# A change to a kernel

A Trainium2 kernel in raw Bass. Each change is traced through the code before it is run; then its result is given, and at the end why.

## The inputs

From the reference program:

~~~python
kernel_name = 'mk_perceiver_d4_seqx_r4_dc8f76'
~~~

The reference program's inputs, by name, type and shape:

~~~text
x: float32 [32, 64, 256]
ctx_1024: float32 [32, 256, 256]
mask_Bx1x1xS2_fk0: float32 [32, 1, 1, 256]
L0_xattn_Wq: float32 [256, 256]
L0_xattn_bq: float32 [256]
L0_xattn_Wk: float32 [256, 256]
L0_xattn_bk: float32 [256]
L0_xattn_Wv: float32 [256, 256]
L0_xattn_bv: float32 [256]
L0_xattn_Wo: float32 [256, 256]
L0_xattn_bo: float32 [256]
L0_attn_gamma: float32 [256]
L0_attn_beta: float32 [256]
L0_attn_Wqkv: float32 [256, 768]
L0_attn_Wout: float32 [256, 256]
L0_ffn_gW1: float32 [256, 256]
L0_ffn_gb1: float32 [256]
L0_ffn_gW2: float32 [8, 256]
L0_ffn_gb2: float32 [8]
L0_ffn_eW1: float32 [8, 1024, 256]
L0_ffn_eb1: float32 [8, 1024]
L0_ffn_eW2: float32 [8, 256, 1024]
L0_ffn_eb2: float32 [8, 256]
L1_xattn_ln_l_w: float32 [256]
L1_xattn_ln_l_b: float32 [256]
L1_xattn_ln_c_w: float32 [256]
L1_xattn_ln_c_b: float32 [256]
L1_xattn_Wq: float32 [256, 1024]
L1_xattn_Wkv: float32 [256, 2048]
L1_xattn_Wo: float32 [1024, 256]
L1_xattn_bo: float32 [256]
L1_attn_wq: float32 [256, 256]
L1_attn_wk: float32 [256, 256]
L1_attn_wv: float32 [256, 256]
L1_attn_wo: float32 [256, 256]
L1_attn_gn_w: float32 [256]
L1_attn_gn_b: float32 [256]
L1_ffn_Wg: float32 [256, 8]
L1_ffn_W_in: float32 [8, 256, 1024]
L1_ffn_W_out: float32 [8, 512, 256]
L2_attn_Wqkv: float32 [768, 256]
L2_attn_bqkv: float32 [768]
L2_attn_Wo: float32 [256, 256]
L2_attn_bo: float32 [256]
L2_attn_wq: float32 [16]
L2_attn_wk: float32 [16]
L2_ffn_tile_sigs: float32 [8, 32]
L2_ffn_W: float32 [8, 256, 256]
L2_ffn_b: float32 [8, 256]
L3_xattn_Wq: float32 [256, 256]
L3_xattn_bq: float32 [256]
L3_xattn_Wk: float32 [256, 256]
L3_xattn_bk: float32 [256]
L3_xattn_Wv: float32 [256, 256]
L3_xattn_bv: float32 [256]
L3_xattn_Wo: float32 [256, 256]
L3_xattn_bo: float32 [256]
L3_attn_W_zf: float32 [256, 128]
L3_attn_b_zf: float32 [128]
L3_attn_W_hf: float32 [256, 128]
L3_attn_b_hf: float32 [128]
L3_attn_W_zs: float32 [256, 128]
L3_attn_b_zs: float32 [128]
L3_attn_W_hs: float32 [256, 128]
L3_attn_b_hs: float32 [128]
L3_attn_W_g: float32 [256, 256]
L3_attn_b_g: float32 [256]
L3_ffn_w_gate: int32 [768, 256]
L3_ffn_w_up: int32 [768, 256]
L3_ffn_w_down: int32 [256, 768]
~~~

## The kernel

This version passes the check below. Parts that the changes do not touch are left out, as marked.

~~~python
import math
from contextlib import ExitStack, contextmanager
import concourse.bass as bass
from concourse import mybir
ALU = mybir.AluOpType
ACT = mybir.ActivationFunctionType
F32 = mybir.dt.float32
I32 = mybir.dt.int32
R32 = mybir.dt.float32r
AX_X = mybir.AxisListType.X
P = 128
BATCH = 32
SEQ = 64
DIM = 256
KC = DIM // P
TOKENS = BATCH * SEQ
# ... lines 17 to 30 left out
        def sb(name, shape, dt=F32):
            return ctx.enter_context(nc.sbuf_tensor(unique(name), shape, dt))
        def ps(name, shape, dt=F32):
            return ctx.enter_context(nc.psum_tensor(unique(name), shape, dt))
        def sem(name):
            s = nc.alloc_semaphore(unique(name))
            sems.append(s)
            return s
# ... lines 39 to 42 left out
    def __init__(self, eng, sem, base=0):
        self.eng, self.sem, self.base, self.n = eng, sem, base, 0
# ... lines 45 to 48 left out
def three_passes(nc, dst, lhs, rhs, start, stop):
    nc.tensor.matmul(dst, lhs[0], rhs[1], start=start, stop=False)
    nc.tensor.matmul(dst, lhs[1], rhs[0], start=False, stop=False)
    return nc.tensor.matmul(dst, lhs[0], rhs[0], start=False, stop=stop)
# ... lines 53 to 62 left out
        def sb(name, shape, dt=F32):
            return ctx.enter_context(nc.sbuf_tensor(unique(name), shape, dt))
        def sem(name):
            s = nc.alloc_semaphore(unique(name))
            kept.append(s)
            return s
# ... lines 69 to 71 left out
        self.w, self.bias = w, bias
        self.W, self.B = sb("pj_w", [P, KC, chunks * P]), sb("pj_b", [P, chunks])
        self.s_w, self.s_b = sem("pj_w_loaded"), sem("pj_bias_loaded")
# ... lines 75 to 80 left out
    def __init__(self, sb, sem, d, ctxT, wkv=None, bk=None, bv=None, ctx=None, wo=None, bo=None):
# ... lines 82 to 86 left out
        self.s_w, self.s_set, self.s_const = sem("weights_loaded"), sem("zeros_set"), sem("constants_ready")
# ... lines 88 to 154 left out
        self.WH, self.WL = sb("cc_wkv_high", [P, KC, 2 * self.INNER], R32), sb("cc_wkv_low", [P, KC, 2 * self.INNER], R32)
# ... lines 156 to 164 left out
        self.s_col, self.s_wh, self.s_wl = sem("columns_loaded"), sem("w_high_ready"), sem("w_low_ready")
# ... lines 166 to 227 left out
        self.W, self.WO = sb("la_wqkv", [P, KC, 3 * DIM]), sb("la_wout", [P, KC, DIM])
        self.SH, self.H8 = sb("la_same_head", [P, P]), sb("la_heads", [P, 8])
        self.s_w = sem("weights_loaded")
# ... lines 231 to 241 left out
        self.s_w = sem("weights_loaded")
# ... lines 243 to 248 left out
class PositionWeights:
    E, DFF = 8, 1024
# ... lines 251 to 282 left out
        self.w, self.W, self.s_w = w, sb("vt_w", [P, KC, DIM]), sem("weights_loaded")
# ... lines 284 to 291 left out
        self.s_w = sem("weights_loaded")
# ... lines 293 to 303 left out
        self.W, self.B, self.WQK = sb("nh_w", [P, KC, 3 * DIM]), sb("nh_bias_rows", [P, 3 * DIM]), sb("nh_rms_weights", [P, 2])
        self.s_w = sem("weights_loaded")
# ... lines 306 to 314 left out
        self.s_w = sem("weights_loaded")
# ... lines 316 to 324 left out
        self.W, self.s_w = sb("te_w", [P, self.E, KC, DIM]), sem("weights_loaded")
# ... lines 326 to 331 left out
        self.W, self.WG = sb("gr_w", [P, KC, 4 * P]), sb("gr_wg", [P, KC, DIM])
        self.B, self.BG = sb("gr_b", [P, 4]), sb("gr_bg", [P, 2])
        self.s_w = sem("weights_loaded")
# ... lines 335 to 340 left out
class QuantisedWeights:
    HID = 768
# ... lines 343 to 346 left out
        self.W = [sb("sw_w", [P, KC, self.HID]) for _ in range(2)]
        self.WD = sb("sw_down", [P, self.HID // P, DIM])
        self.s_w, self.s_f = [sem(f"weights{n}_loaded") for n in range(3)], sem("weights_scaled")
# ... lines 350 to 355 left out
        for n, (src, dst) in enumerate(((self.WI[0], self.W[0]), (self.WI[1], self.W[1]), (self.WDI, self.WD))):
# ... lines 357 to 364 left out
        self.WG, self.OR, self.BE = sb("rt_w", [P, KC, E]), sb("rt_order", [P, E]), sb("rt_before", [P, P])
# ... lines 366 to 403 left out
def layernorm_transposed(nc, X, XNT, ident, ST, twice=False, affine=None, residual=False, rows=None, by_position=False, fresh=False,
                         loads=(), prepare=None, logits=None):
    NU = TILES // 2
    with stage(nc) as (sb, ps, sem):
# ... lines 408 to 411 left out
        left, std2, rstd2, scale = sb("ln_var_left", [P, TILES]), sb("ln_std2", [P, TILES]), sb("ln_rstd2", [P, TILES]), sb("ln_scale", [P, TILES])
# ... lines 413 to 420 left out
        by = scale if twice else rstd
        with nc.Block() as block:
# ... lines 423 to 487 left out
            def _(act):
# ... lines 489 to 500 left out
                for u in range(NU):
# ... lines 502 to 504 left out
                    if affine:
                        for c in range(KC):
                            last = nc.scalar.activation(XNT[:, c, cols], got[:, c].rearrange("p k n -> p (k n)"), ACT.Identity,
                                                        bias=col[:, 1, c:c + 1], scale=col[:, 0, c:c + 1])
# ... lines 509 to 514 left out
def project_transposed(nc, XNT, dst, held, chunks, aside=None):
    TC = 512
    NT = TOKENS // TC
    with stage(nc) as (sb, ps, sem):
        W, B, s_w, s_b = held.W, held.B, held.s_w, held.s_b
        bias = held.bias
# ... lines 521 to 524 left out
        s_wh, s_wl, s_xh, s_xl = (sem("pj_w_high_ready"), sem("pj_w_low_ready"), sem("pj_x_high_ready"), sem("pj_x_low_ready"))
        jobs = [(t, m) for t in range(NT) for m in range(chunks)]
        with nc.Block() as block:
# ... lines 528 to 536 left out
            def _(act):
                def high_weights(m):
                    cols = slice(m * P, (m + 1) * P)
                    nc.scalar.copy(WS[0][:, :, cols], W[:, :, cols]).then_inc(s_wh, 1)
                def high_input(t):
                    if t >= 2:
                        act.wait_ge(s_mm, (t - 1) * chunks)
                    for c in range(KC):
                        nc.scalar.copy(XS[0][:, c, t % 2, :], XNT[:, c, t * TC:(t + 1) * TC]).then_inc(s_xh, 1)
# ... lines 546 to 569 left out
            def _(dve):
                def low_weights(m):
                    cols = slice(m * P, (m + 1) * P)
                    dve.wait_ge(s_wh, m + 1)
                    nc.vector.tensor_tensor(WS[1][:, :, cols], W[:, :, cols], WS[0][:, :, cols].bitcast(F32), ALU.subtract).then_inc(s_wl, 1)
                def low_input(t):
                    for c in range(KC):
                        dve.wait_ge(s_xh, KC * t + c + 1)
                        nc.vector.tensor_tensor(XS[1][:, c, t % 2, :], XNT[:, c, t * TC:(t + 1) * TC],
                                                XS[0][:, c, t % 2, :].bitcast(F32), ALU.subtract).then_inc(s_xl, 1)
# ... lines 580 to 600 left out
def cross_attention(nc, X, ST, QT, ident, ones, held, mask=None):
    OWN = held.OWN
    NB = BATCH
# ... lines 604 to 614 left out
    with stage(nc) as (sb, ps, sem):
# ... lines 616 to 628 left out
        if OWN:
            WH, WL, CH, CL, WO, BO, BK, BVS = held.WH, held.WL, held.CH, held.CL, held.WO, held.BO, held.BK, held.BVS
            s_wl, s_ch, s_cl = held.s_wl, held.s_ch, held.s_cl
# ... lines 632 to 646 left out
        s_w, s_set, s_const, s_ct = held.s_w, held.s_set, held.s_const, held.s_ct
# ... lines 648 to 656 left out
        with nc.Block() as block:
# ... lines 658 to 846 left out
            def _(act):
                def exponentiate(b, n):
                    act.wait_ge(s_mx, 2 * b + n + 1)
                    for a in range(4):
                        p = 4 * n + a
                        last = nc.scalar.activation(PR[b % 2][:, p, :], psS[:, p // 2, (p % 2) * NKEY:(p % 2 + 1) * NKEY], ACT.Exp,
                                                    bias=nmax[b % 2][:, p:p + 1], accum_out=sums[b % 2][:, p:p + 1])
# ... lines 854 to 958 left out
def clipped_cross_attention(nc, X, ST, XNT, QT, ident, ones, held, clip):
    NB, M, D = BATCH, 8, 64
# ... lines 961 to 977 left out
    with stage(nc) as (sb, ps, sem):
        WH, WL, COL = held.WH, held.WL, held.COL
# ... lines 980 to 982 left out
        CH = [sb("cc_ctxT_high", [P, KC, NKEY], R32) for _ in range(2)]
        CL = [sb("cc_ctxT_low", [P, KC, NKEY], R32) for _ in range(2)]
# ... lines 985 to 989 left out
        BO = AQ[0:1, 0:4, :].rearrange("p m d -> p (m d)")
# ... lines 991 to 998 left out
        s_wl, s_col, s_w = held.s_wl, held.s_col, sem("weights_loaded")
# ... lines 1000 to 1003 left out
        s_s, s_e, s_p = sem("scores_ready"), sem("exponentials_ready"), sem("probs_clipped")
# ... lines 1005 to 1010 left out
        with nc.Block() as block:
# ... lines 1012 to 1154 left out
            def _(act):
                def context(b):
# ... lines 1157 to 1159 left out
                    for c in range(KC):
                        last = nc.scalar.activation(CT[:, c, :], psC[1 if b == 1 else 0][:, c * NKEY:(c + 1) * NKEY], ACT.Identity,
                                                    bias=COL[:, 1, c:c + 1], scale=COL[:, 0, c:c + 1])
# ... lines 1163 to 1263 left out
def linear_attention(nc, X, ST, XNT, ident, held):
# ... lines 1265 to 1267 left out
    with stage(nc) as (sb, ps, sem):
        W, WO, SH, H8, s_w = held.W, held.WO, held.SH, held.H8, held.s_w
# ... lines 1270 to 1283 left out
        s_p, s_low, s_ex, s_fk = sem("qkv_projected"), sem("below_zero_ready"), sem("exp_ready"), sem("key_features_ready")
# ... lines 1285 to 1434 left out
def mixed_experts(nc, X, XNT, ident, ones, held, held_by_position):
    E, DFF, TC = 8, 1024, 512
    NT = TOKENS // TC
    with ExitStack() as outer:
# ... lines 1439 to 1442 left out
        with stage(nc) as (sb, ps, sem):
# ... lines 1444 to 1450 left out
            psH = [ps("mg_psh", [P, 512]) for _ in range(2)]
            psG = ps("mg_psg", [P, 512])
            s_h, s_r, s_p = sem("hidden_projected"), sem("hidden_ready"), sem("batch_sums_ready")
            s_m, s_g, s_o = sem("mean_ready"), sem("gates_projected"), sem("gates_spread")
# ... lines 1455 to 1507 left out
def position_experts(nc, X, XNT, ident, held, GB, GR):
    E, DFF = 8, 1024
# ... lines 1510 to 1795 left out
def route_tokens(nc, XN, ones, held):
    E, CAP = held.E, held.CAP
    CHOICES = 2 * TILES
    QT = CAP // P
    SLOTS = E * QT
    G, SLOT, TOKN, xrows, results = held.G, held.SLOT, held.TOKN, held.xrows, held.results
    WI, WO, WIS, WOS = held.WI, held.WO, held.WIS, held.WOS
    s_ih, s_il, s_oh, s_ol = held.s_ih, held.s_il, held.s_oh, held.s_ol
    with stage(nc) as (sb, ps, sem):
        OR, BE, BASE, SPARE, psL, s_c0 = held.OR, held.BE, held.BASE, held.SPARE, held.psL, held.s_c
        Z = sb("rt_zeros", [P, 8, DIM])
# ... lines 1807 to 1821 left out
        B = sb("rt_choice_by_slot_tile", [P, CHOICES, 2, SLOTS], R32)
# ... lines 1823 to 1827 left out
        s_z, s_x, s_q, s_io, s_ct = sem("zeros_set"), sem("rows_stored"), sem("results_zeroed"), sem("counting_summed"), sem("counting_ready")
# ... lines 1829 to 1831 left out
        with nc.Block() as block:
            @block.sync
            def _(sp):
# ... lines 1835 to 1838 left out
                for r in range(0, CHOICES * P, ZR):
                    sp.dma_start(results[r:r + ZR].rearrange("(a p) n -> p a n", p=P), Z[:, :, :]).then_inc(s_q, 16)
# ... lines 1841 to 1846 left out
            def _(pool):
                nc.gpsimd.memset(Z[:, :, :], 0.0).then_inc(s_z, 1)
# ... lines 1849 to 1866 left out
            def _(act):
                act.wait_ge(s_io, 1)
                nc.scalar.copy(IOTA[:, :], psN[:, 0:P]).then_inc(s_ct, 1)
                act.wait_ge(s_mx, 1)
                nc.scalar.activation(PRB[:, :, :], L[:, :, :], ACT.Exp).then_inc(s_e, 1)
                for c in range(KC):
                    act.wait_ge(held.s_wi, 16)
                    nc.scalar.copy(WIS[0][0][:, c, :], WI[:, c, :]).then_inc(s_ih, 1)
                act.wait_ge(held.s_wo, 16)
                nc.scalar.copy(WOS[0][0][:, :, :], WO[:, :, :]).then_inc(s_oh, 1)
                act.wait_ge(s_eq, 1)
                nc.scalar.activation(B[:, :, 0, :], EQ[:, :, :], ACT.Copy, scale=LANE[:, 0:1]).then_inc(s_b, 1)
            @block.vector
            def _(dve):
# ... lines 1881 to 1884 left out
                nc.vector.tensor_tensor(L[:, :, :], PL, m[:, :].unsqueeze(2).broadcast_to(S), ALU.subtract).then_inc(s_mx, 1)
# ... lines 1886 to 1896 left out
                nc.vector.tensor_tensor(WOS[0][1][:, :, :], WO[:, :, :], WOS[0][0][:, :, :].bitcast(F32), ALU.subtract).then_inc(s_ol, 1)
# ... lines 1898 to 1936 left out
                for c in range(KC):
                    dve.wait_ge(s_ih, c + 1)
                    nc.vector.tensor_tensor(WIS[0][1][:, c, :], WI[:, c, :], WIS[0][0][:, c, :].bitcast(F32), ALU.subtract).then_inc(s_il, 1)
# ... lines 1940 to 1956 left out
def routed_experts(nc, X, ST, XNT, XN, ident, held):
    E, F, CAP = held.E, held.F, held.CAP
    NF = F // P
    CHOICES = 2 * TILES
# ... lines 1961 to 1964 left out
    WI, WO, WIS, WOS = held.WI, held.WO, held.WIS, held.WOS
    s_r, s_ih, s_il, s_oh, s_ol = held.s_r, held.s_ih, held.s_il, held.s_oh, held.s_ol
    with stage(nc) as (sb, ps, sem):
# ... lines 1968 to 1975 left out
        psG = [ps("re_psg", [P, 512]) for _ in range(2)]
        psD = [ps("re_psd", [P, 512]) for _ in range(2)]
        s_xh, s_hf, s_hh = sem("rowsT_high_ready"), sem("hidden_product_ready"), sem("hidden_high_ready")
        s_st = [sem(f"results{u}_scattered") for u in range(2)]
        s_fl, s_xt, s_up, s_ge = sem("rows_flipped"), sem("rowsT_ready"), sem("up_projected"), sem("gelu_ready")
        s_h, s_dn, s_yr = sem("hidden_ready"), sem("down_projected"), sem("result_ready")
        GROUPS = 8
        TG = TILES // GROUPS
        s_g, s_x = [sem(f"choices{g}_loaded") for g in range(GROUPS)], sem("x_updated")
# ... lines 1985 to 1999 left out
        with nc.Block() as block:
            @block.sync
            def _(sp):
# ... lines 2003 to 2009 left out
                for g in range(GROUPS):
                    for k in range(2):
                        r = (k * TILES + g * TG) * P
                        sp.dma_start(YG[k][:, g * TG:(g + 1) * TG, :], results[r:r + TG * P].rearrange("(t p) n -> p t n", p=P)).then_inc(s_g[g], 16)
# ... lines 2014 to 2026 left out
            def _(pe):
# ... lines 2028 to 2036 left out
                def up(e):
# ... lines 2038 to 2040 left out
                    for k in range(NU):
# ... lines 2042 to 2044 left out
                        for dst, off in ((psA, 0), (psG, F)):
                            for c in range(KC):
                                cols, rows = slice(off + f * P, off + (f + 1) * P), slice(h * HALF, (h + 1) * HALF)
                                last = three_passes(nc, dst[k % 2][:, 0:HALF], [w[:, c, cols] for w in WIS[u]],
                                                    [x[:, c, rows] for x in XT[u]], c == 0, c == KC - 1)
                        last.then_inc(s_up, 1)
                def down(e, j):
                    u, n = e % 2, e * QT + j
                    if j == 0:
                        pe.wait_ge(s_ol, e + 1)
                        pe.wait_ge(s_h, e * NU + NU)
                    if n >= 2:
                        pe.wait_ge(s_yr, n - 1)
                    for f in range(NF):
                        last = three_passes(nc, psD[n % 2][:, 0:DIM], [h[:, f, j * P:(j + 1) * P] for h in HT[u]],
# ... lines 2060 to 2069 left out
            def _(act):
                def exchange(e, done):
# ... lines 2072 to 2075 left out
                    for j in range(QT):
                        n = e * QT + j
                        act.wait_ge(s_fl, n + 1)
                        nc.scalar.copy(XT[e % 2][0][:, :, j * P:(j + 1) * P], psF[n % 2][:, :, :]).then_inc(s_xh, 1)
                def high_hidden(e, k):
                    f, h = k // 2, k % 2
                    act.wait_ge(s_hf, e * NU + k + 1)
                    nc.scalar.copy(HT[e % 2][0][:, f, h * HALF:(h + 1) * HALF], HF[k % 2][:, :]).then_inc(s_hh, 1)
                def high_in(e, c):
# ... lines 2085 to 2087 left out
                    nc.scalar.copy(WIS[e % 2][0][:, c, :], WI[:, c, :]).then_inc(s_ih, 1)
                def high_out(e):
# ... lines 2090 to 2092 left out
                    nc.scalar.copy(WOS[e % 2][0][:, :, :], WO[:, :, :]).then_inc(s_oh, 1)
                def gelu(e):
                    for k in range(NU):
# ... lines 2096 to 2099 left out
                        if k:
                            high_hidden(e, k - 1)
                        split_weights(e, k, high_in, high_out)
                    high_hidden(e, NU - 1)
                in_order(gelu, exchange)
            @block.vector
            def _(dve):
                def low_hidden(e, k):
                    f, h = k // 2, k % 2
                    dve.wait_ge(s_hh, e * NU + k + 1)
                    cols = slice(h * HALF, (h + 1) * HALF)
                    nc.vector.tensor_tensor(HT[e % 2][1][:, f, cols], HF[k % 2][:, :], HT[e % 2][0][:, f, cols].bitcast(F32),
                                            ALU.subtract).then_inc(s_h, 1)
                def low_in(e, c):
                    dve.wait_ge(s_ih, e * KC + c + 1)
                    nc.vector.tensor_tensor(WIS[e % 2][1][:, c, :], WI[:, c, :], WIS[e % 2][0][:, c, :].bitcast(F32), ALU.subtract).then_inc(s_il, 1)
                def low_out(e):
                    dve.wait_ge(s_oh, e + 1)
                    nc.vector.tensor_tensor(WOS[e % 2][1][:, :, :], WO[:, :, :], WOS[e % 2][0][:, :, :].bitcast(F32), ALU.subtract).then_inc(s_ol, 1)
                def hidden(e):
                    if e >= 2:
                        dve.wait_ge(s_dn, (e - 1) * QT)
                    for k in range(NU):
                        dve.wait_ge(s_ge, e * NU + k + 1)
                        if e * NU + k >= 2:
                            dve.wait_ge(s_h, e * NU + k - 1)
                        nc.vector.tensor_tensor(HF[k % 2][:, :], psG[k % 2][:, 0:HALF], GE[k % 2][:, :], ALU.mult).then_inc(s_hf, 1)
                        if k:
                            low_hidden(e, k - 1)
                        split_weights(e, k, low_in, low_out)
                    low_hidden(e, NU - 1)
# ... lines 2131 to 2142 left out
                def low_rows(e, j):
                    n = e * QT + j
                    dve.wait_ge(s_xh, n + 1)
                    cols = slice(j * P, (j + 1) * P)
                    nc.vector.tensor_tensor(XT[e % 2][1][:, :, cols], psF[n % 2][:, :, :],
                                            XT[e % 2][0][:, :, cols].bitcast(F32), ALU.subtract).then_inc(s_xt, 1)
                in_order(hidden, exchange)
                for g in range(GROUPS):
                    dve.wait_ge(s_g[g], 32)
# ... lines 2152 to 2163 left out
def values_by_token(nc, XNT, VA, held):
    with stage(nc) as (sb, ps, sem):
        W, s_w = held.W, held.s_w
        out = [ps("vt_ps", [P, 512]) for _ in range(4)]
        s_mm, s_st, s_zero = sem("multiplied"), sem("stored"), sem("zeros_set")
        with nc.Block() as block:
# ... lines 2170 to 2174 left out
            def _(pe):
                pe.wait_ge(s_w, 16)
                for t in range(TILES):
                    if t >= 4:
                        pe.wait_ge(s_st, t - 3)
                    for c in range(KC):
                        last = nc.tensor.matmul(out[t % 4][:, 0:DIM], XNT[:, c, t * P:(t + 1) * P], W[:, c, :],
# ... lines 2182 to 2189 left out
def normed_heads(nc, XNT, QKT, VA, ident, held):
    with stage(nc) as (sb, ps, sem):
        W, B, WQK, s_w = held.W, held.B, held.WQK, held.s_w
# ... lines 2193 to 2198 left out
        s_one, s_p, s_b, s_v, s_sq, s_r = (sem("ones_set"), sem("projected"), sem("qk_ready"),
# ... lines 2200 to 2202 left out
        with nc.Block() as block:
# ... lines 2204 to 2208 left out
            def _(pe):
                pe.wait_ge(s_w, 48)
                for t in range(TILES):
                    if t >= 2:
                        pe.wait_ge(s_v, t - 1)
                    for dst, lo, hi in ((psQ[t % 2][:, :], 0, 2 * DIM), (psV[t % 2][:, 0:DIM], 2 * DIM, 3 * DIM)):
                        for c in range(KC):
                            last = nc.tensor.matmul(dst, XNT[:, c, t * P:(t + 1) * P], W[:, c, lo:hi], start=(c == 0),
                                                    stop=(c == KC - 1))
                    last.then_inc(s_p, 1)
# ... lines 2219 to 2226 left out
            def _(act):
# ... lines 2228 to 2236 left out
                with act.Fori(0, TILES // 2) as i:
                    for u in range(2):
                        act.wait_ge(s_f, i * 2 + (u + 1))
                        for m in range(2):
                            last = nc.scalar.activation(QKT[:, 2 * m:2 * m + 2, bass.ds(i * 2 * P + u * P, P)],
                                                        psF[u][:, 2 * m:2 * m + 2, :], ACT.Copy, scale=WQK[:, m:m + 1])
                        last.then_inc(s_out, 1)
            @block.vector
            def _(dve):
# ... lines 2246 to 2252 left out
                with dve.Fori(0, TILES // 2) as i:
                    for u in range(2):
                        dve.wait_ge(s_p, i * 2 + (u + 1))
                        nc.vector.tensor_tensor(RAW[:, i * 2 + u, :], psQ[u][:, :], B[:, 0:2 * DIM], ALU.add).then_inc(s_b, 1)
                        nc.vector.tensor_tensor(VA[:, i * 2 + u, :, 0:4:3, :], psV[u][:, 0:DIM].rearrange("p (a h d) -> p a h d", a=8, h=2),
                                                B[:, 2 * DIM:3 * DIM].rearrange("p (a h d) -> p a h d", a=8, h=2), ALU.add).then_inc(s_v, 1)
# ... lines 2259 to 2271 left out
def softmax_attention(nc, X, ST, QKT, VA, ident, held):
    NR = 4
    with stage(nc) as (sb, ps, sem):
        WO, BO, H8, s_w = held.WO, held.BO, held.H8, held.s_w
# ... lines 2276 to 2291 left out
        s_mx, s_mv, s_e, s_sum, s_ri, s_p = (sem("max_ready"), sem("scores_moved"), sem("exponentials_ready"), sem("sums_ready"),
# ... lines 2293 to 2295 left out
        with nc.Block() as block:
            @block.gpsimd
            def _(pool):
# ... lines 2299 to 2306 left out
                def normalise(i):
# ... lines 2308 to 2310 left out
                    nc.gpsimd.tensor_tensor(PR[i % 2][:, :, :], EX[i % 2][:, :, :],
                                            rinv[i % 2][:, :].unsqueeze(2).broadcast_to([P, 16, SEQ]), ALU.mult).then_inc(s_p, 1)
# ... lines 2313 to 2324 left out
            def _(pe):
# ... lines 2326 to 2338 left out
                def flip(i, n):
                    pe.wait_ge(s_p, i + 1)
# ... lines 2341 to 2381 left out
            def _(act):
                def exponentiate(i):
                    act.wait_ge(s_mv, i + 1)
                    if i >= 2:
                        act.wait_ge(s_p, i - 1)
                    nc.scalar.activation(EX[i % 2][:, :, :].rearrange("p a k -> p (a k)"), SC[:, :, :].rearrange("p a k -> p (a k)"),
                                         ACT.Exp).then_inc(s_e, 1)
                def turned(i):
                    act.wait_ge(s_t, 2 * i + 1)
                    nc.scalar.copy(PT[i % 2][:, 0:4, :], psT[0][:, :, :]).then_inc(s_ta, 1)
                def attended(i):
                    act.wait_ge(s_o, i + 1)
                    for b in range(2):
                        last = nc.scalar.copy(AT[i % 2][:, :, b * SEQ:(b + 1) * SEQ], psO[b][:, 0:P].rearrange("p (g q) -> p g q", g=KC))
# ... lines 2396 to 2405 left out
            def _(dve):
                def take(i):
# ... lines 2408 to 2413 left out
                    nc.vector.tensor_tensor(SC[:, :, :].rearrange("p (r a) k -> p r a k", r=NR), four,
                                            most[:, :].rearrange("p (r a) -> p r a", r=NR).unsqueeze(3).broadcast_to([P, NR, 4, SEQ]),
                                            ALU.subtract).then_inc(s_mv, 1)
                def add_up(i):
# ... lines 2418 to 2420 left out
                    if i >= 2:
                        dve.wait_ge(s_p, i - 1)
# ... lines 2423 to 2449 left out
def retention_attention(nc, X, ST, QKT, VA, held):
    NR = 4
    with stage(nc) as (sb, ps, sem):
        WO, H8, DEC, SH, GN, s_w = held.WO, held.H8, held.DEC, held.SH, held.GN, held.s_w
# ... lines 2454 to 2462 left out
        rstd, scale = sb("rn_rstds", [P, 2, KC]), sb("rn_scales", [P, 2, KC])
# ... lines 2464 to 2474 left out
        with nc.Block() as block:
# ... lines 2476 to 2543 left out
            def _(act):
# ... lines 2545 to 2552 left out
                def result(i):
# ... lines 2554 to 2556 left out
                    for b in range(2):
                        for g in range(KC):
                            last = nc.scalar.activation(AT[i % 2][:, g, b * SEQ:(b + 1) * SEQ], C[i % 2][:, b, g, :], ACT.Identity,
                                                        bias=GN[:, 1, g:g + 1], scale=scale[:, b, g:g + 1])
# ... lines 2561 to 2571 left out
            def _(dve):
# ... lines 2573 to 2585 left out
                def center(i):
# ... lines 2587 to 2591 left out
                    nc.vector.tensor_tensor(C[i % 2][:, :, :, :], O, mean[:, :, :].unsqueeze(3).broadcast_to([P, 2, KC, SEQ]),
                                            ALU.subtract).then_inc(s_c, 1)
# ... lines 2594 to 2603 left out
                def scales(i):
# ... lines 2605 to 2609 left out
                    nc.vector.tensor_tensor(scale[:, :, :], rstd[:, :, :], GN[:, 0, :].unsqueeze(1).broadcast_to([P, 2, KC]),
# ... lines 2611 to 2641 left out
def choose_tiles(nc, X, ident, ones, WHICH, BT, d):
    E = 8
    with stage(nc) as (sb, ps, sem):
        B = sb("ct_b", [E, DIM])
# ... lines 2646 to 2653 left out
        top, scr, which = sb("ct_top", [P, 1]), sb("ct_scratch", [P, 1]), sb("ct_which", [P, 1])
        OHT = sb("ct_onehotT", [E, P])
        psS, psT, psB = ps("ct_pss", [P, 512]), ps("ct_pst", [P, 512]), ps("ct_psb", [P, KC, SEQ])
        s_in, s_one, s_w, s_sn, s_sc, s_d, s_oh, s_t, s_oht, s_b = (
            sem("x_loaded"), sem("ones_set"), sem("small_loaded"), sem("signs_ready"), sem("scores_ready"), sem("dve_step"),
            sem("onehot_ready"), sem("onehot_flipped"), sem("onehotT_ready"), sem("biases_picked"))
        with nc.Block() as block:
            @block.sync
            def _(sp):
# ... lines 2663 to 2665 left out
                sp.dma_start(B[:, :], d["L2_ffn_b"]).then_inc(s_w, 16)
# ... lines 2667 to 2674 left out
            def _(pe):
# ... lines 2676 to 2682 left out
                for c in range(KC):
                    last = nc.tensor.matmul(psB[:, c, :], B[:, c * P:(c + 1) * P], OHT[:, 0:SEQ], start=True, stop=True)
                last.then_inc(s_b, 1)
            @block.vector
            def _(dve):
# ... lines 2688 to 2691 left out
                nc.vector.tensor_tensor(SN[:, :], SN[:, :], lt[:, :], ALU.subtract).then_inc(s_sn, 1)
# ... lines 2693 to 2703 left out
def tiled_experts(nc, X, XNT, ident, WHICH, BT, held):
    E, GS, RING = 8, 4, 4
    NJ = SEQ // (2 * GS)
    with stage(nc) as (sb, ps, sem):
        W, s_w = held.W, held.s_w
# ... lines 2709 to 2717 left out
        def pick(eng, copy, j, qs, done):
# ... lines 2719 to 2721 left out
            for k in range(2):
                for q in qs:
# ... lines 2724 to 2726 left out
                    last = copy(WS[:, g % RING, q:q + 1, :, :].rearrange("p a c n -> p a (c n)"),
                                W[:, bass.ds(e, 1), :, :].rearrange("p a c n -> p a (c n)"))
            last.then_inc(done, 1)
        with nc.Block() as block:
# ... lines 2731 to 2777 left out
            def _(act):
                def take(j):
                    act.wait_ge(s_y, j + 1)
                    if j >= 2:
                        act.wait_ge(s_f, j - 1)
                    nc.scalar.copy(Y[j % 2][:, :, :], psY[j % 2][:, :, :]).then_inc(s_ye, 1)
                pick(act, nc.scalar.copy, 0, (2,), s_wa)
                pick(act, nc.scalar.copy, 1, (2,), s_wa)
                for j in range(NJ):
                    take(j)
                    if j + 2 < NJ:
                        pick(act, nc.scalar.copy, j + 2, (2,), s_wa)
            @block.vector
            def _(dve):
                def by_token(j):
                    dve.wait_ge(s_f, j + 1)
                    s = slice(2 * j * GS, 2 * (j + 1) * GS)
                    nc.vector.tensor_tensor(YT[:, :, :, s].rearrange("p c b s -> p c s b"),
                                            psF[j % 2][:, :, :, :].rearrange("p c k (q b) -> p c (k q) b", b=BATCH),
                                            BT[:, :, s].unsqueeze(3).broadcast_to([P, KC, 2 * GS, BATCH]), ALU.add).then_inc(s_fe, 1)
                pick(dve, nc.vector.tensor_copy, 0, (0, 1), s_wd)
                pick(dve, nc.vector.tensor_copy, 1, (0, 1), s_wd)
                for j in range(NJ):
                    if j + 2 < NJ:
                        pick(dve, nc.vector.tensor_copy, j + 2, (0, 1), s_wd)
                    by_token(j)
                for u in range(TILES // 2):
                    dve.wait_ge(s_t, u + 1)
                    x = X[:, 2 * u:2 * u + 2, :]
                    nc.vector.tensor_tensor(x, psX[u % 2][:, :, :], x, ALU.add).then_inc(s_x, 1)
def gated_recurrence(nc, X, ST, XNT, ident, held, aside):
    TC = 512
    NT = TOKENS // TC
    with stage(nc) as (sb, ps, sem):
# ... lines 2812 to 2817 stand in the diff
        psH = [ps("gr_psh", [P, 512]) for _ in range(2)]
        psG = [ps("gr_psg", [P, 512]) for _ in range(2)]
        psT = [ps("gr_pst", [P, 2, DIM]) for _ in range(2)]
        s_p, s_z, s_k, s_v, s_zero = (sem("projected"), sem("z_ready"), sem("keep_ready"), sem("input_ready"),
# ... lines 2822 to 2850 stand in the diff
                    if t:
                        pe.wait_ge(s_x, 2 * t)
                    for j in range(TC // P):
                        for c in range(KC):
# ... lines 2855 to 2861 stand in the diff
                    if t + 1 < NT:
                        project(t + 1, 0)
                    if t:
                        flip(t - 1)
                    if t + 1 < NT:
                        project(t + 1, 1)
                    gate(t)
                flip(NT - 1)
            @block.scalar
            def _(act):
                def update_gate(t, m):
                    act.wait_ge(s_p, 2 * t + m + 1)
# ... lines 2874 to 2888 stand in the diff
                    for m in range(2):
                        out_gate(t, m)
            @block.vector
            def _(dve):
# ... lines 2893 to 2899 stand in the diff
                    nc.vector.memset(K[:, m, 0:TC:SEQ], 0.0).then_inc(s_zero, 1)
                    dve.wait_ge(s_zero, n + 1)
                    dve.wait_ge(s_v, n + 1)
                    if t >= 2:
                        dve.wait_ge(s_g, 2 * (t - 1))
                    nc.vector.tensor_tensor_scan(H[t % 2][:, m, :], K[:, m, :], V[:, m, :], 0.0, ALU.mult, ALU.add).then_inc(s_h, 1)
                def gated(t, m):
                    dve.wait_ge(s_ga, 2 * t + m + 1)
                    if t and m == 0:
                        dve.wait_ge(s_t, 2 * t)
                    nc.vector.tensor_tensor(O[:, m, :], GA[:, m, :], H[t % 2][:, m, :], ALU.mult).then_inc(s_o, 1)
                def update(t):
                    for j in range(2):
                        dve.wait_ge(s_t, 2 * t + j + 1)
                        x = X[:, 4 * t + 2 * j:4 * t + 2 * j + 2, :]
                        nc.vector.tensor_tensor(x, psT[j][:, :, :], x, ALU.add).then_inc(s_x, 1)
                def statistics(t):
                    for j in range(2):
                        dve.wait_ge(s_x, 2 * t + j + 1)
# ... lines 2919 to 2925 stand in the diff
                    if t + 1 < NT:
                        recur(t + 1, 0)
                    if t:
                        update(t - 1)
                    if t + 1 < NT:
                        recur(t + 1, 1)
                    if t:
                        statistics(t - 1)
                    for m in range(2):
                        gated(t, m)
                update(NT - 1)
                statistics(NT - 1)
def swiglu_quantised(nc, X, XNT, held):
    HID, TC = 768, 512
    NF = HID // P
    NT = TOKENS // TC
    TPC = TC // P
    ORDER = [("up", 0), ("up", 1), ("down", 0), ("up", 2), ("down", 1), ("up", 3), ("down", 2), ("down", 3)]
    with stage(nc) as (sb, ps, sem):
        W, WD, s_f = held.W, held.WD, held.s_f
        SI = [sb("sw_silu", [P, TC]) for _ in range(2)]
        HF = [sb("sw_hidden", [P, TC]) for _ in range(2)]
        WS = [[sb("sw_w_part", [P, KC, HID], R32) for _ in range(2)] for _ in range(2)]
        WDS = [sb("sw_down_part", [P, NF, DIM], R32) for _ in range(2)]
        XS = [sb("sw_x_part", [P, KC, 2, TC], R32) for _ in range(2)]
        HT = [[sb("sw_hidden_part", [P, NF, TC], R32) for _ in range(2)] for _ in range(2)]
        psG = [ps("sw_psg", [P, 512]) for _ in range(2)]
        psU = [ps("sw_psu", [P, 512]) for _ in range(2)]
        psD = [ps("sw_psd", [P, 512]) for _ in range(2)]
        s_wh, s_wl, s_xh, s_xl = sem("w_high_ready"), sem("w_low_ready"), sem("x_high_ready"), sem("x_low_ready")
        s_dh, s_dl = sem("down_high_ready"), sem("down_low_ready")
        s_hf, s_hh = sem("hidden_product_ready"), sem("hidden_high_ready")
        s_up, s_si, s_h, s_dn, s_x = sem("up_projected"), sem("silu_ready"), sem("hidden_ready"), sem("down_projected"), sem("x_updated")
        with nc.Block() as block:
            @block.tensor
            def _(pe):
                def up(n):
                    for f in range(NF):
# ... lines 2964 to 2966 left out
                        for u, dst in enumerate((psG, psU)):
                            if n == 0:
                                pe.wait_ge(s_wl, 2 * f + u + 1)
                            for c in range(KC):
                                if f == 0 and u == 0:
                                    pe.wait_ge(s_xl, KC * n + c + 1)
                                last = three_passes(nc, dst[k % 2][:, :], [w[:, c, f * P:(f + 1) * P] for w in WS[u]],
                                                    [x[:, c, n % 2, :] for x in XS], c == 0, c == KC - 1)
                        last.then_inc(s_up, 1)
                def down(n):
                    if n == 0:
                        pe.wait_ge(s_dl, 1)
                    pe.wait_ge(s_h, (n + 1) * NF)
                    for j in range(TPC):
# ... lines 2981 to 2983 left out
                        for f in range(NF):
                            last = three_passes(nc, psD[k % 2][:, 0:DIM], [h[:, f, j * P:(j + 1) * P] for h in HT[n % 2]],
# ... lines 2986 to 2993 left out
            def _(act):
                def high_input(t):
                    if t >= 2:
                        act.wait_ge(s_up, (t - 1) * NF)
                    for c in range(KC):
                        nc.scalar.copy(XS[0][:, c, t % 2, :], XNT[:, c, t * TC:(t + 1) * TC]).then_inc(s_xh, 1)
                def high(k):
# ... lines 3001 to 3004 left out
                    nc.scalar.copy(HT[n % 2][0][:, f, :], HF[k % 2][:, :]).then_inc(s_hh, 1)
                def gate(k):
# ... lines 3007 to 3009 left out
                    nc.scalar.activation(SI[k % 2][:, :], psG[k % 2][:, :], ACT.Silu).then_inc(s_si, 1)
                high_input(0)
                act.wait_ge(s_f, 3)
                for f in range(NF):
                    cols = slice(f * P, (f + 1) * P)
                    for u in range(2):
                        nc.scalar.copy(WS[u][0][:, :, cols], W[u][:, :, cols]).then_inc(s_wh, 1)
                for what, n in ORDER:
                    if what == "down":
                        continue
                    for f in range(NF):
# ... lines 3021 to 3024 left out
                        if k == 0:
                            nc.scalar.copy(WDS[0][:, :, :], WD[:, :, :]).then_inc(s_dh, 1)
                        if f == 2 and n + 1 < NT:
                            high_input(n + 1)
                    high(n * NF + NF - 1)
            @block.vector
            def _(dve):
                def low_input(t):
                    for c in range(KC):
                        dve.wait_ge(s_xh, KC * t + c + 1)
                        nc.vector.tensor_tensor(XS[1][:, c, t % 2, :], XNT[:, c, t * TC:(t + 1) * TC],
                                                XS[0][:, c, t % 2, :].bitcast(F32), ALU.subtract).then_inc(s_xl, 1)
                def low(k):
                    n, f = k // NF, k % NF
                    dve.wait_ge(s_hh, k + 1)
                    nc.vector.tensor_tensor(HT[n % 2][1][:, f, :], HF[k % 2][:, :], HT[n % 2][0][:, f, :].bitcast(F32),
                                            ALU.subtract).then_inc(s_h, 1)
                def product(k):
                    dve.wait_ge(s_si, k + 1)
                    if k >= 2:
                        dve.wait_ge(s_h, k - 1)
                    nc.vector.tensor_tensor(HF[k % 2][:, :], psU[k % 2][:, :], SI[k % 2][:, :], ALU.mult).then_inc(s_hf, 1)
                low_input(0)
                for f in range(NF):
                    cols = slice(f * P, (f + 1) * P)
                    for u in range(2):
                        dve.wait_ge(s_wh, 2 * f + u + 1)
                        nc.vector.tensor_tensor(WS[u][1][:, :, cols], W[u][:, :, cols], WS[u][0][:, :, cols].bitcast(F32),
                                                ALU.subtract).then_inc(s_wl, 1)
                for what, n in ORDER:
                    if what == "up":
                        for f in range(NF):
# ... lines 3057 to 3060 left out
                            if k == 0:
                                dve.wait_ge(s_dh, 1)
                                nc.vector.tensor_tensor(WDS[1][:, :, :], WD[:, :, :], WDS[0][:, :, :].bitcast(F32),
                                                        ALU.subtract).then_inc(s_dl, 1)
                            if f == 2 and n + 1 < NT:
                                low_input(n + 1)
# ... lines 3067 to 3079 left out
        XNT = ctx.enter_context(nc.sbuf_tensor("x_normed_transposed", [P, KC, TOKENS], F32))
# ... lines 3081 to 3213 left out
def more_arrays(arrays, inputs):
# ... lines 3215 to 3244 left out
    arrays["expert_order"] = np.broadcast_to(np.arange(8, 0, -1, dtype=f), (128, 8)).copy()
    arrays["queue_starts"] = np.broadcast_to(np.arange(8, dtype=f) * 640, (128, 8)).copy()
# ... lines 3247 to 3255 left out
~~~

## The check

Each version is built for the chip and then run in the instruction-level simulator with its race detector on. The run must end, and the outputs must be finite and agree with the reference within bounds. A version can fail by a data race, a semaphore race, a deadlock, NaN or inf, wrong values, a read of memory that it has not written, or a refusal by the build. The simulator fills memory that was never written with NaN and refuses most reads of bytes that still belong to an earlier tile.

## Change 1, to the kernel above

~~~diff
--- before.py
+++ after.py
@@ -2812,6 +2812,12 @@
         W, WG, B, BG, s_w = held.W, held.WG, held.B, held.BG, held.s_w
         Z, K, V = (sb("gr_z", [P, 2, TC]), sb("gr_keep", [P, 2, TC]), sb("gr_input", [P, 2, TC]))
         H = [sb("gr_h", [P, 2, TC]) for _ in range(2)]
+        NB = sb("gr_neg_b", [P, 2])
+        WH, WL = sb("gr_w_high", [P, KC, 2, 2, P], R32), sb("gr_w_low", [P, KC, 2, 2, P], R32)
+        WGH, WGL = sb("gr_wg_high", [P, KC, DIM], R32), sb("gr_wg_low", [P, KC, DIM], R32)
+        XH, XL = sb("gr_x_high", [P, KC, 2, TC], R32), sb("gr_x_low", [P, KC, 2, TC], R32)
+        HH, HL = sb("gr_h_high", [P, 2, 2, TC], R32), sb("gr_h_low", [P, 2, 2, TC], R32)
+        W4 = W[:, :, :].rearrange("p c (a m n) -> p c a m n", a=2, m=2)
         GA = sb("gr_gate", [P, 2, TC])
         O = sb("gr_out", [P, 2, TC])
         psZ = [ps("gr_psz", [P, 512]) for _ in range(2)]
@@ -2822,29 +2828,55 @@
                                            sem("batch_starts_cleared"))
         s_h, s_g, s_ga, s_o, s_t, s_x = (sem("h_ready"), sem("gate_projected"), sem("gate_ready"), sem("out_ready"),
                                          sem("out_flipped"), sem("x_updated"))
+        s_nb, s_wh, s_wl, s_gh, s_gl = (sem("neg_bias_ready"), sem("w_high_ready"), sem("w_low_ready"), sem("wg_high_ready"),
+                                        sem("wg_low_ready"))
+        s_xh, s_xl, s_hh, s_hl = sem("x_high_ready"), sem("x_low_ready"), sem("h_high_ready"), sem("h_low_ready")
         with nc.Block() as block:
             @block.gpsimd
             def _(pool):
+                def low_input(t):
+                    pool.wait_ge(s_xh, t + 1)
+                    nc.gpsimd.tensor_tensor(XL[:, :, t % 2, :], XNT[:, :, t * TC:(t + 1) * TC], XH[:, :, t % 2, :].bitcast(F32),
+                                            ALU.subtract).then_inc(s_xl, 1)
+                def low_hidden(t):
+                    for m in range(2):
+                        pool.wait_ge(s_hh, 2 * t + m + 1)
+                        nc.gpsimd.tensor_tensor(HL[:, m, t % 2, :], H[t % 2][:, m, :], HH[:, m, t % 2, :].bitcast(F32),
+                                                ALU.subtract).then_inc(s_hl, 1)
+                pool.wait_ge(s_w, 64)
+                nc.gpsimd.tensor_scalar(NB[:, :], B[:, 0:2], -1.0, None, ALU.mult).then_inc(s_nb, 1)
+                low_input(1)
+                pool.wait_ge(s_gh, 1)
+                nc.gpsimd.tensor_tensor(WGL[:, :, :], WG[:, :, :], WGH[:, :, :].bitcast(F32), ALU.subtract).then_inc(s_gl, 1)
+                for t in range(NT):
+                    low_hidden(t)
+                    if t + 2 < NT:
+                        low_input(t + 2)
                 aside.prepare(pool)
             @block.tensor
             def _(pe):
                 def project(t, m):
                     if t:
-                        pe.wait_ge(s_z, 2 * (t - 1) + m + 1)
+                        pe.wait_ge(s_k, 2 * (t - 1) + m + 1)
                         pe.wait_ge(s_v, 2 * (t - 1) + m + 1)
-                    for n, dst in ((m, psZ[m]), (2 + m, psH[m])):
+                    else:
+                        pe.wait_ge(s_wl, m + 1)
+                    pe.wait_ge(s_xl, t + 1)
+                    for a, dst in ((0, psZ[m]), (1, psH[m])):
                         for c in range(KC):
-                            last = nc.tensor.matmul(dst[:, :], W[:, c, n * P:(n + 1) * P], XNT[:, c, t * TC:(t + 1) * TC],
-                                                    start=(c == 0), stop=(c == KC - 1))
+                            last = three_passes(nc, dst[:, :], (WH[:, c, a, m, :], WL[:, c, a, m, :]),
+                                                (XH[:, c, t % 2, :], XL[:, c, t % 2, :]), c == 0, c == KC - 1)
                     last.then_inc(s_p, 1)
                 def gate(t):
-                    pe.wait_ge(s_h, 2 * t + 2)
+                    pe.wait_ge(s_hl, 2 * t + 2)
                     if t:
                         pe.wait_ge(s_ga, 2 * t)
+                    else:
+                        pe.wait_ge(s_gl, 1)
                     for m in range(2):
                         for c in range(KC):
-                            last = nc.tensor.matmul(psG[m][:, :], WG[:, c, m * P:(m + 1) * P], H[t % 2][:, c, :], start=(c == 0),
-                                                    stop=(c == KC - 1))
+                            last = three_passes(nc, psG[m][:, :], (WGH[:, c, m * P:(m + 1) * P], WGL[:, c, m * P:(m + 1) * P]),
+                                                (HH[:, c, t % 2, :], HL[:, c, t % 2, :]), c == 0, c == KC - 1)
                         last.then_inc(s_g, 1)
                 def flip(t):
                     pe.wait_ge(s_o, 2 * t + 2)
@@ -2855,7 +2887,6 @@
                             last = nc.tensor.transpose(psT[j // 2][:, j % 2, c * P:(c + 1) * P], O[:, c, j * P:(j + 1) * P], ident[:, :])
                         if j % 2:
                             last.then_inc(s_t, 1)
-                pe.wait_ge(s_w, 64)
                 project(0, 0)
                 project(0, 1)
                 for t in range(NT):
@@ -2874,15 +2905,40 @@
                     if t:
                         act.wait_ge(s_v, 2 * (t - 1) + m + 1)
                     nc.scalar.activation(Z[:, m, :], psZ[m][:, :], ACT.Sigmoid, bias=B[:, m:m + 1]).then_inc(s_z, 1)
+                    if t:
+                        act.wait_ge(s_h, 2 * (t - 1) + m + 1)
+                    else:
+                        act.wait_ge(s_nb, 1)
+                    nc.scalar.activation(K[:, m, :], psZ[m][:, :], ACT.Sigmoid, bias=NB[:, m:m + 1], scale=-1.0).then_inc(s_k, 1)
                 def out_gate(t, m):
                     act.wait_ge(s_g, 2 * t + m + 1)
                     if t:
                         act.wait_ge(s_o, 2 * (t - 1) + m + 1)
                     nc.scalar.activation(GA[:, m, :], psG[m][:, :], ACT.Sigmoid, bias=BG[:, m:m + 1]).then_inc(s_ga, 1)
+                def high_weights(m):
+                    nc.scalar.copy(WH[:, :, :, m, :], W4[:, :, :, m, :]).then_inc(s_wh, 1)
+                def high_input(t):
+                    if t >= 2:
+                        act.wait_ge(s_p, 2 * (t - 1))
+                    nc.scalar.copy(XH[:, :, t % 2, :], XNT[:, :, t * TC:(t + 1) * TC]).then_inc(s_xh, 1)
+                def high_hidden(t):
+                    if t >= 2:
+                        act.wait_ge(s_g, 2 * (t - 1))
+                    for m in range(2):
+                        act.wait_ge(s_h, 2 * t + m + 1)
+                        nc.scalar.copy(HH[:, m, t % 2, :], H[t % 2][:, m, :]).then_inc(s_hh, 1)
                 act.wait_ge(s_w, 64)
+                high_weights(0)
+                high_input(0)
+                high_weights(1)
+                high_input(1)
                 for m in range(2):
                     update_gate(0, m)
+                nc.scalar.copy(WGH[:, :, :], WG[:, :, :]).then_inc(s_gh, 1)
                 for t in range(NT):
+                    high_hidden(t)
+                    if t + 2 < NT:
+                        high_input(t + 2)
                     for m in range(2):
                         if t + 1 < NT:
                             update_gate(t + 1, m)
@@ -2893,7 +2949,6 @@
                 def recur(t, m):
                     n = 2 * t + m
                     dve.wait_ge(s_z, n + 1)
-                    nc.vector.tensor_scalar(K[:, m, :], Z[:, m, :], -1.0, 1.0, ALU.mult, ALU.add).then_inc(s_k, 1)
                     nc.vector.scalar_tensor_tensor(V[:, m, :], psH[m][:, :], B[:, 2 + m:3 + m], Z[:, m, :], ALU.add,
                                                    ALU.mult).then_inc(s_v, 1)
                     dve.wait_ge(s_k, n + 1)
@@ -2919,7 +2974,14 @@
                         for k in range(2):
                             n = 4 * t + 2 * j + k
                             nc.vector.bn_stats(ST[:, n, :], X[:, n, :])
+                def low_weights(m):
+                    dve.wait_ge(s_wh, m + 1)
+                    nc.vector.tensor_tensor(WL[:, :, :, m, :], W4[:, :, :, m, :], WH[:, :, :, m, :].bitcast(F32), ALU.subtract).then_inc(s_wl, 1)
                 dve.wait_ge(s_w, 64)
+                low_weights(0)
+                dve.wait_ge(s_xh, 1)
+                nc.vector.tensor_tensor(XL[:, :, 0, :], XNT[:, :, 0:TC], XH[:, :, 0, :].bitcast(F32), ALU.subtract).then_inc(s_xl, 1)
+                low_weights(1)
                 for m in range(2):
                     recur(0, m)
                 for t in range(NT):
~~~

### Trace

1. The diff, hunk by hunk.
   - Hunk 1 adds `NB`, R32 pairs `WH/WL`, `WGH/WGL`, `XH/XL`, `HH/HL` and the view `W4` of `W`.
   - Hunk 2 adds semaphores `s_nb, s_wh, s_wl, s_gh, s_gl, s_xh, s_xl, s_hh, s_hl`. GpSimd gains `low_input`, `low_hidden`, the negated bias and `WGL`. `project` and `gate` become three-pass matmuls with new waits.
   - Hunk 3 drops `pe.wait_ge(s_w, 64)`.
   - Hunk 4 makes ScalarE compute `K` from `psZ`, and adds the high copies.
   - Hunk 5 removes the VectorE write of `K`.
   - Hunk 6 adds VectorE `low_weights` and the low part of input 0.

2. Sizes. TOKENS = 2048 and TC = 512, so NT = 4 and KC = 2. `WH` holds 2·2·2·128 = 1024 words, 4 KiB a partition. `XH`, `XL`, `HH` and `HL` are 8 KiB each; `WGH` and `WGL` 2 KiB each. Growth is about 44 KiB plus 8 bytes. The rest of the allocation is left out, so the total cannot be formed.

3. Operand legality. GpSimd touches `XL, XNT, XH, HL, H, HH, NB, B, WGL, WG, WGH`, all SBUF. The Trainium skill's GPSIMD page forbids PSUM to that engine, and no PSUM tensor appears. `WH[:, :, :, m, :]` against `W4[:, :, :, m, :]` is [128, 2, 2, 128] on both sides. `NB[:, m:m + 1]` is a [P, 1] bias.

4. `K = sigmoid(-(psZ + b))` with `scale=-1.0` and bias `-b` equals 1 − Z. `NB` is read first after `act.wait_ge(s_nb, 1)`. The values hold.

5. Does anything overwrite `psZ[m]` before the second sigmoid reads it? `project(t, m)` now waits `s_k >= 2(t-1)+m+1`. The `K` increments run in order (0,0), (0,1), (1,0)..., so for t=1, m=0 the value 1 means K(0,0) has read the bank. Closed, and `s_v` still covers `psH[m]`.

6. Is `K[:, m, :]` overwritten while a scan reads it? ScalarE waits `s_h >= 2(t-1)+m+1`; for t=1, m=1 that is 2, the scan of (0,1). The VectorE memset of batch starts follows in `recur`, whose `dve.wait_ge(s_k, n + 1)` is kept in context before it. Ordered.

7. Removed `pe.wait_ge(s_w, 64)`: TensorE no longer reads `W` or `WG`. ScalarE, VectorE and GpSimd each wait 64 themselves before reading. `WGH, WGL` reach TensorE through `s_gl >= 1`, whose producer waited on `s_gh`.

8. Ring reuse of `H` and `HH`. `high_hidden(2)` waits `s_g >= 2`, both groups of gate(0). Gate(0) waited `s_hl >= 2`, so `HL(0)` was written from `H[0]` and `HH(0)` before that. The scan into `H[0]` at t=2 waits `s_g >= 2` as well. Slot reuse holds; t=3 repeats it with 4.

9. Ring reuse of `XH`. `high_input(2)` waits `s_p >= 2`, both projections of t=0. `high_input(3)` waits 4. `low_input(2)` waits `s_xh >= 3`, after that copy, so `XL` slot 0 is past its readers.

10. Deadlock? At t=0, ScalarE does `high_hidden(0)` (needs `s_h` 2), then `high_input(2)` (needs `s_p` 2), which are already reachable. TensorE at t=0 runs project(1,0) needing `s_k` 1, `s_v` 1, `s_xl` 2, then project(1,1), then gate(0) needing `s_hl` 2 and `s_gl` 1. GpSimd reaches `low_hidden(0)` after `low_input(1)` and `WGL`; `s_gh` is incremented before the ScalarE loop. At t=1, project(2,·) needs `s_xl` 3, given by `low_input(2)` after `low_hidden(0)`, which needs `s_xh` 3. At t=2, `s_xl` 4 comes from `low_input(3)` after `low_hidden(1)`. No cycle in the printed lines.

11. Who increments `s_xl`? VectorE: `nc.vector.tensor_tensor(XL[:, :, 0, :], ...).then_inc(s_xl, 1)` after `dve.wait_ge(s_xh, 1)`. GpSimd: `low_input(1)`, after `pool.wait_ge(s_xh, 2)`, then t=2 and t=3. TensorE: project(0, m) waits `s_xl >= 1`.

12. Question: can GpSimd's t=1 increment be the one that meets `s_xl >= 1`? GpSimd's path to it is `s_w >= 64`, `NB`, then `s_xh >= 2`. The second `s_xh` comes from ScalarE, whose queue is `high_weights(0)`, `high_input(0)`, `high_weights(1)`, `high_input(1)`. None of these waits on VectorE: `high_input` waits on `s_p` only from t=2. So GpSimd's subtraction waits for nothing VectorE has done.

13. VectorE's path to its increment is `s_w`, `low_weights(0)`, `s_xh >= 1`, the subtraction. Nothing there orders it before GpSimd. The overview page of the Trainium skill says the engines run in parallel and synchronise only through semaphores, so both orders are allowed.

14. Does another wait of project(0,0) close this? It waits `s_wl >= 1`, from `low_weights(0)`, issued on VectorE before the `XL` slot 0 subtraction; it says nothing of that later instruction. So with `s_wl` at 1 and `s_xl` at 1 from GpSimd, the third operand `XL[:, c, 0, :]` may be read while VectorE has not written it. project(0,1) waits `s_wl >= 2`, from `low_weights(1)`, but comes after project(0,0). project(1,0) waits `s_xl >= 2`, both increments, and is sound.

15. By likely timing the VectorE part is first: it starts after one 1024-element ScalarE copy, while GpSimd waits through two more copies. Values would then come out right, and slot 0 would be written by the time of the read. The order is by luck, and the wait is met by either of two unordered increments.

16. Other new semaphores each have one incrementing engine: `s_xh, s_wh, s_gh, s_hh, s_k` from ScalarE, `s_wl` from VectorE, `s_hl, s_gl, s_nb` from GpSimd. Only `s_xl` has two.

17. Forecast. Space cannot be summed, and no deadlock, wrong value or slot overwrite was found. The fault met first is `pe.wait_ge(s_xl, t + 1)` at t=0: increments from VectorE and GpSimd, unordered with each other, can each meet it. The unordered read of `XL` slot 0 is its consequence. A semaphore race is expected to be reported.

Verdict before the run: it fails with a semaphore race (chance of passing: 7 in 100).

### Result

The version failed with a semaphore race.

~~~text
SemaphoreRace: Pool (I-40572) increments semaphore 199:s31_x_low_ready_1 from 1 to 2 and is not ordered after PE (I-40605)'s wait for it >= 1, which can be met by DVE (I-40912) (incremented it to 1) and also by this update: on hardware the wait may pass after either.
~~~

## Trying a fix

Steps 12 to 14 found this fault: semaphore 199 is `s_xl`, PE (I-40605) is project(0, 0), DVE (I-40912) stores `XL` slot 0 and Pool (I-40572) is `low_input(1)`. A repair must order Pool's increment after DVE's; a Pool wait does so.

~~~diff
--- before.py
+++ after.py
@@ -2846,4 +2846,5 @@
                 pool.wait_ge(s_w, 64)
                 nc.gpsimd.tensor_scalar(NB[:, :], B[:, 0:2], -1.0, None, ALU.mult).then_inc(s_nb, 1)
+                pool.wait_ge(s_xl, 1)
                 low_input(1)
                 pool.wait_ge(s_gh, 1)
~~~

Only VectorE can now raise `s_xl` to 1; GpSimd's three increments follow that one, so every count names one set of writes. The new wait cannot close a cycle: VectorE needs only `s_w`, `s_wh` and `s_xh` before it, and `NB` is already issued. The remaining risk is a fault hidden behind the first, likely in left-out lines such as `aside.prepare`, or in the bounds; the ring waits checked above hold, so a pass is expected. Chance of passing: 87 in 100.

The patched version passed the check.

The run confirms a legal build, a clean race detector, no deadlock and values within bounds; the patched version was not run on a chip. The patch cures the fault, but with more order than the data needs: `low_input(1)` no longer overlaps freely with VectorE's part for slot 0. The words "must order Pool's increment after DVE's" were too strict: ordering it after PE's wait, or giving each engine its own semaphore, would also repair the fault. The change itself stays whole, and no other printed semaphore that it added has two incrementing engines.

## Why change 1 failed

A wait for at least a count may be followed by an increment that it did not count, and that could meet it in place of one it counted, only if that increment is ordered after the wait, or after the increments the wait counted. In change 1 Pool's increment was ordered after neither; the patch supplies the second. Before the change TensorE read `XNT` directly, and `gated_recurrence` had no low part and no `s_xl`.

The result on a chip could be wrong if Pool's increment came first: the overview page says engines run in parallel and synchronise only through semaphores. That order is likely rare and was not run.

The trace in hindsight. Steps 11 to 14 decided it.

Step 14's "the third operand `XL[:, c, 0, :]`" holds as the third argument of a matmul call. `three_passes` issues `lhs[0], rhs[1]` first, and `rhs[1]` is `XL`, so the low part of the input is the moving operand of the first of the three matmuls. The conclusion stands.

Step 15 is incomplete where it says the VectorE part "starts after one 1024-element ScalarE copy": the 512-element copy `high_weights(0)` and VectorE's own `low_weights(0)` also come before it. GpSimd still waits through two further copies.

Step 16 counts `s_k` among the new semaphores. It existed before; the change only moved its increment from VectorE to ScalarE.

The message bears out, for that run, the order that step 15 called likely. The patched version's pass shows that the allocation fits, though step 2 could not form its total from the printed lines, and agrees with what steps 5 to 10 found on slot reuse and deadlock.

To carry over. When a change splits the production of one ring of slots between two engines, check that each wait on their shared semaphore can be met only by the increments it means; an increment that a wait does not count, and that could meet it in place of one it counts, must be ordered after that wait or after the increments that the wait counts, or each engine needs its own semaphore.
